# A change to a kernel

A Trainium2 kernel in raw Bass. Each change is traced through the code before it is run; then its result is given, and at the end why.

## The inputs

From the reference program:

~~~python
kernel_name = 'mk_gps_d1_gnn_r8_85a073'
~~~

The reference program's inputs, by name, type and shape:

~~~text
x: float32 [1250, 1024]
src: int32 [41250]
dst: int32 [41250]
L0_gnn_W: float32 [1024, 1024]
L0_gnn_b: float32 [1024]
L0_mix_Wq: float32 [1024, 1024]
L0_mix_bq: float32 [1024]
L0_mix_Wk: float32 [1024, 1024]
L0_mix_bk: float32 [1024]
L0_mix_Wv: float32 [1024, 1024]
L0_mix_bv: float32 [1024]
L0_mix_Wo: float32 [1024, 1024]
L0_mix_bo: float32 [1024]
L0_ffn_w1_w: float32 [512, 1024]
L0_ffn_w1_s: float32 [512]
L0_ffn_w2_w: float32 [512, 1024]
L0_ffn_w2_s: float32 [512]
L0_ffn_h1_w: float32 [512, 512]
L0_ffn_h1_s: float32 [512]
L0_ffn_h2_w: float32 [512, 512]
L0_ffn_h2_s: float32 [512]
L0_ffn_w3_w: float32 [1024, 512]
L0_ffn_w3_s: float32 [1024]
~~~

## The kernel

This version passes the check below. Parts that the changes do not touch are left out, as marked.

~~~python
from contextlib import ExitStack
import concourse.bass as bass
from concourse import mybir
F32 = mybir.dt.float32
F32R = mybir.dt.float32r
BF16 = mybir.dt.bfloat16
F16 = mybir.dt.float16
I32 = mybir.dt.int32
U16 = mybir.dt.uint16
I16 = mybir.dt.int16
ALU = mybir.AluOpType
ACT = mybir.ActivationFunctionType
AX = mybir.AxisListType
RMAX = bass.bass_isa.ReduceOp.max
P = 128
N = 1250
D = 1024
HID = 512
E = 41250
NT = -(-N // P)
KD = D // P
# ... lines 22 to 33 stand in the diff
WCOLS = WIN * NT
NWIN = NT * P // WIN
WPT = P // WIN
CHUNKS = [(0, 418), (418, 416), (834, 416)]
RING = 10
PHI_BUFS = 3
STAGE_A = 10
STAGE_B = 4
HI_ACT = 64
LO_POOL = 10
LO_DVE = 40
SECOND = 72
BY_HAND = (*range(66, 72), *range(74, 80))
LO_FIRST = (3, 5, 7)
WO_BUFS = 4
PH_BUFS = 3
XR_BUFS = 3
EXACT_COUNT = 4096
# ... lines 52 to 58 stand in the diff
EARLY = [(f, o, 369) for o in (512, 881) for f in range(KD)]
LATE = [(f, o, 256) for o in (256, 0) for f in range(KD)]
PIECES = EARLY + LATE
LATE_BUFS = 4
def pieces_of(t):
    return range(2 * t, 2 * t + 2) if t < len(EARLY) // 2 else range(0)
def pieces_before(t):
    return len(EARLY) + (0 if t >= 4 else KD if t >= 2 else 2 * KD)
def tile_of(i):
    return i if i < NT else MIX_ORDER[i - NT]
GATED = [(f, c) for c in (2, 1, 0) for f in range(2)] + [(2 + f, c) for c in range(3) for f in range(2)]
def rows(t):
    return min(P, N - t * P)
def units():
# ... lines 73 to 85 left out
    u += [("g1", f, c) for c in range(3) for f in range(KH)]
    u += [("g2", f, c) for c in range(3) for f in range(KH)]
    u += [("y", t, h) for t in range(NT) for h in range(2)]
    return {name: i for i, name in enumerate(u)}
# ... lines 90 to 94 left out
SLAB_END.update({M0 + KD - 1: UNIT["mix", 0, MIX_ORDER[-1]], A0 + KD - 1: UNIT["b", 1, 0], B0 + KD - 1: UNIT["b", 3, 2],
                 C0 + KH - 1: UNIT["g1", KH - 1, 2], D0 + KH - 1: UNIT["g2", KH - 1, 2]})
def windows_of(step):
    if 10 <= step < 37:
        return list(range(3 * (step - 10), min(3 * (step - 9), NWIN)))
# ... lines 100 to 102 left out
def tile_ended(step):
    return [w // WPT for w in windows_of(step) if w % WPT == WPT - 1]
def build(nc, x, src_cols, dst_cols, dst_rows, wslices, wo, bkv, bq, gb, bo, scales, w3s, out):
    with ExitStack() as ctx:
        def sb(name, shape, dt, where=ctx):
            return where.enter_context(nc.sbuf_tensor(name, shape, dt))
        def sem(name):
            return ctx.enter_context(nc.semaphore(name))
        PS = ctx.enter_context(nc.psum_tensor("PS", [P, 8, 512], F32))
# ... lines 112 to 121 left out
        cmx = sb("cmx", [P, 16], F32)
        stats = sb("stats", [P, 2, 12], F32)
        eps_sb = cmx[:, 15:16]
        mv = sb("mv", [P, 2, 2], F32)
        ln = sb("ln", [P, 2, 6], F32)
        big_i = sb("big_i", [P, 1], I32)
        more_i = sb("more_i", [P, 1], I32)
        bounds = sb("bounds", [P, 2 * NWIN], I32)
        with ExitStack() as r1:
            stage_x = sb("stage_x", [P, STAGE_A - STAGE_B, 512], F32, r1)
        wo_sb = sb("wo_sb", [P, WO_BUFS, 512], F32)
        ph_in = sb("ph_in", [P, PH_BUFS, 418], F32)
        with ExitStack() as r2:
# ... lines 135 to 147 stand in the diff
            kmin = sb("kmin", [P, 2, 256], F32, r2)
            kexp = sb("kexp", [P, 2, 256], F32, r2)
            phik = sb("phik", [P, 2, 256], F32, r2)
# ... lines 151 to 156 stand in the diff
        with ExitStack() as r2:
            m1 = sb("m1", [P, 2, KD, 512], F32R, r2)
            bo_sb = sb("bo_sb", [P, D], F32, r2)
        hid_t = sb("hid_t", [P, 2, KH, N], F32R)
        sb("pad2", [P, 2 * NT * 512 - 2 * KH * N], F32)
        with ExitStack() as r3:
            xrow = sb("xrow", [P, 2, D], F32, r3)
            xn = sb("xn", [P, 2, D], F32, r3)
# ... lines 165 to 175 stand in the diff
            kvb = sb("kvb", [P, 2, 512], F32, r3)
        with ExitStack() as r3:
            zblk = sb("zblk", [P, KD, P], F32, r3)
            qmin = sb("qmin", [P, 2, 418], F32, r3)
            qrel = sb("qrel", [P, 2, 418], F32, r3)
            rec = sb("rec", [P, 2, 418], F32, r3)
            phiq = sb("phiq", [P, PHI_BUFS, N], F32, r3)
        with ExitStack() as r3:
            ctu = sb("ctu", [P, 2, NT, P], U16, r3)
            cf = sb("cf", [P, 2, NT, P], F32R, r3)
            clo = sb("clo", [P, NT, P], F32R, r3)
            xh = sb("xh", [P, 2, 512], F32, r3)
            gt = sb("gt", [P, 512], F32, r3)
            gb_sb = sb("gb_sb", [P, 2, 512], F32, r3)
# ... lines 190 to 201 left out
        w_hi = sem("w_hi")
        w_ready = sem("w_ready")
        w_used = sem("w_used")
        consts = sem("consts")
        edges_in = sem("edges_in")
        small_in = sem("small_in")
        x_in = [sem(f"x_in{i}") for i in range(2)]
        kvb_in = [sem(f"kvb_in{i}") for i in range(2)]
        var_ready = sem("var_ready")
        std_ready = sem("std_ready")
        rstd_ready = sem("rstd_ready")
        xn_ready = sem("xn_ready")
        tr_done = sem("tr_done")
# ... lines 215 to 220 stand in the diff
        keys_got = [sem(f"keys_got{i}") for i in range(NT)]
        kcur_ready = sem("kcur_ready")
        kmin_ready = sem("kmin_ready")
        kexp_ready = sem("kexp_ready")
        phik_ready = sem("phik_ready")
        ksum_ready = sem("ksum_ready")
        s_done = sem("s_done")
        st_ready = sem("st_ready")
        z_cleared = sem("z_cleared")
        onehot = sem("onehot")
        adj_done = sem("adj_done")
        cnt_ready = sem("cnt_ready")
        ct_ready = sem("ct_ready")
        csum_ready = sem("csum_ready")
        deg_done = sem("deg_done")
        ct_stored = [sem(f"ct_stored{i}") for i in range(2)]
        ex_ready = sem("ex_ready")
        ex_used = sem("ex_used")
        ex_added = sem("ex_added")
        qmin_ready = sem("qmin_ready")
        qact_ready = sem("qact_ready")
        phiq_ready = sem("phiq_ready")
        den_done = sem("den_done")
        den_read = sem("den_read")
        rec_ready = sem("rec_ready")
        phin_ready = sem("phin_ready")
        phin_stored = [sem(f"phin_stored{i}") for i in range(PHI_BUFS)]
        root_deg = sem("root_deg")
        deg_copied = sem("deg_copied")
        dinv_ready = sem("dinv_ready")
        cmx_ready = sem("cmx_ready")
        cmx_all = sem("cmx_all")
# ... lines 253 to 324 left out
            i = uses.index(n) + 1
            return [m for m in uses[i:i + 1] if not n < SECOND <= m or stage_slot(m) < STAGE_B]
        def weight_hi(eng, copy, n):
            k = slices[n]
            i = stage_slot(n)
            eng.wait_ge(stage_in[i], 16 * (stage_uses[i].index(n) + 1))
            if k >= RING:
                wait_released(eng, k - RING)
            copy(ring[:, slot(k), 0, :], stage_buf(n)).then_inc(w_hi, 1)
        def weight_lo(eng, n):
            k = slices[n]
            eng.wait_ge(w_hi, n + 1)
            if n:
# ... lines 338 to 343 stand in the diff
        @block.sync
        def _(sp):
            sp.dma_start(xrow[:, 0, :], xrows(x, 0)).then_inc(x_in[0], 16)
            sp.dma_start(xrow[:, 1, :], xrows(x, 1)).then_inc(x_in[1], 16)
            sp.dma_start(e_src[:], src_cols).then_inc(edges_in, 16)
            sp.dma_start(e_dst[:], dst_cols).then_inc(edges_in, 16)
            sp.dma_start(d_rows[0:ROWS_P], dst_rows).then_inc(edges_in, 16)
            for s in range(2):
                sp.dma_start(kvb[:, s, :], bkv[s:s + 1, :].to_broadcast([P, 512])).then_inc(kvb_in[s], 16)
            sp.dma_start(bq_sb[:], bq).then_inc(small_in, 16)
            sp.dma_start(scl[:], scales).then_inc(small_in, 16)
            for t in range(2, NT):
                sp.wait_ge(xn_ready, t - 1)
                sp.dma_start(xrow[0:rows(t), t % 2, :], xrows(x, t)).then_inc(x_in[t % 2], 16)
            def kvb_load(s):
                sp.wait_ge(s_done, (NT + 1) * (s - 1))
                sp.dma_start(kvb[:, s % 2, :], bkv[s:s + 1, :].to_broadcast([P, 512])).then_inc(kvb_in[s % 2], 16)
            def phin_store(f):
                sp.wait_ge(phin_ready, 3 * (f + 1))
                sp.dma_start(phin_d[f], phiq[:, f % PHI_BUFS, :]).then_inc(phin_stored[f % PHI_BUFS], 16)
            def keys_load(dt):
                if dt == 0:
                    sp.wait_ge(bounds_ready, 1)
                    sp.wait_ge(keys_ready, 1)
                if dt >= KEY_BUFS:
# ... lines 369 to 376 stand in the diff
                if step in (NT + 1, 2 * NT + 1):
                    kvb_load(step // NT + 1)
                for dt in (tile_ended(step - 1) if step >= 1 else []):
                    sp.wait_ge(ct_ready, dt + 1)
                    sp.dma_start(ct_d[dt], ctile[:, dt % 2].rearrange("p a b -> p (a b)")).then_inc(ct_stored[dt % 2], 16)
                    if dt + KEY_BUFS < NT:
                        keys_load(dt + KEY_BUFS)
                if step >= 40 and (step - 40) % 3 == 2 and (step - 40) // 3 >= 1:
                    phin_store((step - 40) // 3 - 1)
            phin_store(KD - 1)
            for b in range(PHI_BUFS):
                sp.wait_ge(phin_stored[b], 16 * len(range(b, KD, PHI_BUFS)))
            for b in range(2):
# ... lines 390 to 418 left out
            sp.dma_start(gb_sb[:].rearrange("p a b -> p (a b)"), gb.to_broadcast([P, D])).then_inc(gb_in, 16)
# ... lines 420 to 428 left out
            for i in range(2 * NT):
# ... lines 430 to 440 left out
                if i == 2 * NT - 1:
# ... lines 442 to 446 left out
                    sp.dma_start(bo_sb[:], bo.to_broadcast([P, D])).then_inc(bo_in, 16)
# ... lines 448 to 458 left out
            sp.dma_start(w3s_sb[:], w3s.to_broadcast([P, D])).then_inc(w3s_in, 16)
            for j, t in enumerate(MIX_ORDER):
# ... lines 461 to 484 left out
        def _(pool):
            chain = [0]
            def link(ins):
                chain[0] += 1
                ins.then_inc(pool_chain, 1)
                pool.wait_ge(pool_chain, chain[0])
# ... lines 491 to 495 left out
            nc.gpsimd.affine_select(out=ident[:], in_=ident[:], compare_op=ALU.not_equal, fill=1.0, base=0,
                                    pattern=[[-1, P]], channel_multiplier=1).then_inc(consts, 1)
# ... lines 498 to 505 left out
                for m in loads_freed_by(n):
                    pool.wait_ge(w_ready, n + 1)
                    load(m)
            for n in range(KD):
                weights(n)
            link(nc.gpsimd.memset(eps_sb, DEN_EPS))
            nc.gpsimd.memset(ones[:], 1.0).then_inc(consts, 1)
            nc.gpsimd.memset(st_blk[:], 0.0).then_inc(consts, 1)
            nc.gpsimd.iota(iota_i[:], [[1, WCOLS]], base=0, channel_multiplier=0).then_inc(consts, 1)
            nc.gpsimd.iota(d_id[:, 0, :], [[1, ROWS_T]], base=1, channel_multiplier=ROWS_T,
                           allow_small_or_imprecise_dtypes=True).then_inc(consts, 1)
            nc.gpsimd.iota(d_id[:, 1, :], [[-1, ROWS_T]], base=int(BIG), channel_multiplier=-ROWS_T,
                           allow_small_or_imprecise_dtypes=True).then_inc(consts, 1)
            nc.gpsimd.iota(thr[:], [[WIN, NWIN]], base=0, channel_multiplier=0,
# ... lines 520 to 525 stand in the diff
                weights(n)
            pool.wait_ge(cmx_ready, 1)
            nc.gpsimd.partition_all_reduce(cmx[:, 12:13], cmx[:, 11:12], P, RMAX).then_inc(cmx_all, 1)
            for n in range(42, HI_ACT - 6):
                weights(n)
            def ctu_load(t):
                if t >= 2:
                    pool.wait_ge(clo_ready, t - 1)
                pool.dma_start(ctu[:, t % 2].rearrange("p a b -> p (a b)"), ct_d[t]).then_inc(ctu_in[t % 2], 16)
            for b in range(PHI_BUFS):
                pool.wait_ge(phin_stored[b], 16 * len(range(b, KD, PHI_BUFS)))
            for b in range(2):
                pool.wait_ge(ct_stored[b], 16 * NT // 2)
# ... lines 539 to 553 left out
        def _(act):
# ... lines 555 to 578 left out
            def adj_out(w):
                dt, j = divmod(w, WPT)
# ... lines 581 to 635 left out
            def sums_out():
                act.wait_ge(s_done, sums_of(39))
                for g in range(2):
                    o = slice(64 * g, 64 * g + 64)
# ... lines 640 to 738 left out
            for i, (f, c) in enumerate(GATED):
# ... lines 740 to 754 left out
            for g in range(2):
                for i in range(12):
                    c, f = divmod(i, KH)
                    o, n = CHUNKS[c]
                    u = UNIT[("g1", "g2")[g], f, c]
# ... lines 760 to 771 left out
        def _(dve):
            chain = [0]
            def link(ins):
                chain[0] += 1
                ins.then_inc(dve_chain, 1)
                dve.wait_ge(dve_chain, chain[0])
            def ln_stats(i):
# ... lines 779 to 784 left out
                dve.tensor_scalar(ln[0:r, i % 2, 0:1], mv[0:r, i % 2, 1:2], LN_EPS, None,
                                  ALU.add).then_inc(var_ready, 1)
            def newton(v, root, y, tmp, tmp2, last):
                link(dve.reciprocal(y, root))
                link(dve.tensor_tensor(tmp, y, y, ALU.mult))
                link(dve.tensor_tensor(tmp2, tmp, v, ALU.mult))
                link(dve.tensor_scalar(tmp, tmp2, -0.5, 1.5, ALU.mult, ALU.add))
                return dve.tensor_tensor(last, y, tmp, ALU.mult)
            def ln_finish(i):
# ... lines 794 to 798 left out
                link(dve.tensor_scalar(t3, y, y, v, ALU.mult, ALU.mult))
                link(dve.tensor_scalar(t3, t3, -0.5, 1.5, ALU.mult, ALU.add))
                link(dve.tensor_scalar(out, y, t3, None, ALU.mult))
                dve.tensor_scalar(shift, mv[0:r, i % 2, 0:1], out, -1.0, ALU.mult, ALU.mult).then_inc(rstd_ready, 1)
            def transposed_lo(i):
                t = tile_of(i)
                for g in range(2):
                    dve.wait_ge(tr_hi, 2 * i + g + 1)
                    o = slice(t * P, t * P + rows(t))
                    dve.tensor_tensor(act_t[:, 1, 4 * g:4 * g + 4, o],
                                      PS[:, 5 + g, :].rearrange("p (a b) -> p a b", a=4)[:, :, 0:rows(t)],
                                      act_t[:, 0, 4 * g:4 * g + 4, o].bitcast(F32), ALU.subtract).then_inc(tr_lo, 1)
            def edge_keys():
                dve.wait_ge(edges_in, 48)
                dve.wait_ge(consts, 7)
                link(dve.tensor_scalar(e_hi[:], e_src[:], 7, None, ALU.logical_shift_right))
                link(dve.tensor_scalar(e_src[:], e_src[:], P - 1, None, ALU.bitwise_and))
                link(dve.tensor_copy(keys[:, :, 0], e_src[:]))
                dve.scalar_tensor_tensor(keys[:, :, 1], e_dst[:], float(NT), e_hi[:], ALU.mult, ALU.add).then_inc(keys_ready, 1)
                dve.wait_ge(keys_ready, 1)
            def edge_constants():
                link(dve.memset(key_off[:, :, 0], 0.0))
                link(dve.tensor_scalar(key_off[:, :, 1], thr[:], float(-NT), None, ALU.mult))
                link(dve.tensor_copy(iota_c[:], iota_i[:]))
                for j in range(2):
                    link(dve.tensor_copy(iota_2[:, :, j], iota_i[:]))
                link(dve.tensor_copy(ident_u[:], ident[:]))
            def edge_ranges():
                a = slice(0, ROWS_P)
                link(dve.memset(smax[:], 0.0))
                link(dve.tensor_reduce(d_rng[a, 0, :], d_rows[a], AX.X, ALU.min))
                link(dve.tensor_reduce(d_rng[a, 1, :], d_rows[a], AX.X, ALU.max))
                link(dve.tensor_scalar(d_rng[a, 0, :], d_rng[a, 0, :], 1.0 - WIN, None, ALU.add))
                edge_score(0)
            def edge_scores():
                edge_score(1)
                edge_score(2)
            def edge_score(t):
                a = slice(0, ROWS_P)
                lo, hi = score[a, 0, :, t], score[a, 1, :, t]
                link(dve.tensor_scalar(lo, thr[a], d_rng[a, 0, t:t + 1], None, ALU.is_ge))
                link(dve.scalar_tensor_tensor(lo, thr[a], d_rng[a, 1, t:t + 1], lo, ALU.is_le, ALU.mult))
                link(dve.tensor_scalar(hi, lo, d_id[a, 0, t:t + 1], None, ALU.mult))
                link(dve.tensor_scalar(lo, lo, d_id[a, 1, t:t + 1], None, ALU.mult))
            def edge_most():
                a = slice(0, ROWS_P)
                dve.tensor_reduce(smax[a].rearrange("p (a b) -> p a b", a=2), score[a], AX.X, ALU.max).then_inc(score_ready, 1)
# ... lines 846 to 857 stand in the diff
                return dve.value_load(bounds[0:1, NWIN + w:NWIN + w + 1], min_val=0, max_val=NCH + 1)
# ... lines 859 to 867 stand in the diff
                dt, j = divmod(w, WPT)
                b = w % OH_BUFS
                if w >= OH_BUFS:
                    dve.wait_ge(adj_done, w - OH_BUFS + 1)
                if j == 0:
                    group_keys(dt)
                def pairs(k, n):
                    return k.rearrange("p (a b) -> p a b", b=2).unsqueeze(2).to_broadcast([P, PAIRS, n, 2])
                def count(n):
                    return iota_2[:, 0:n, :].unsqueeze(1).to_broadcast([P, PAIRS, n, 2])
                dve.tensor_tensor(oh_src[:, b], count(P), pairs(kcur[:, dt % 2, j, 0], P), ALU.is_equal)
# ... lines 879 to 885 stand in the diff
                        end = end_chunk(w)
                        to = ctile[:, dt % 2, :, j * WIN:(j + 1) * WIN]
                        with dve.If(end > first + STATIC_CHUNKS):
# ... lines 889 to 895 stand in the diff
                                dve.reg_add(trips, trips, 1)
                                dve.wait_ge(ex_used, dve.snap(trips))
                                dve.tensor_tensor(to, to, PS[:, 7, EX_COL:EX_COL + WCOLS].rearrange("p (a b) -> p b a", a=WIN),
                                                  ALU.add).then_inc(ex_added, 1)
                                dve.wait_ge(ex_added, dve.snap(trips))
            def count_tile(dt, more):
                dve.wait_ge(cnt_ready, WPT * (dt + 1))
                extra_counts(dt, more)
                c = ctile[:, dt % 2, dt, :]
                dve.tensor_tensor(c, c, ident_u[:], ALU.add).then_inc(ct_ready, 1)
                dve.wait_ge(ct_ready, dt + 1)
                if dt >= 2:
                    dve.wait_ge(deg_done, dt - 1)
                link(dve.tensor_tensor(cadd[:, 0:5], ctile[:, dt % 2, 0:5], ctile[:, dt % 2, 5:10], ALU.add))
                link(dve.tensor_tensor(cadd[:, 5:7], cadd[:, 0:2], cadd[:, 2:4], ALU.add))
                link(dve.tensor_tensor(cadd[:, 7], cadd[:, 5], cadd[:, 6], ALU.add))
                dve.tensor_tensor(csum[:, dt % 2, :], cadd[:, 7], cadd[:, 4], ALU.add).then_inc(csum_ready, 1)
                dve.wait_ge(csum_ready, dt + 1)
                link(dve.tensor_reduce(cmx[:, dt:dt + 1], csum[:, dt % 2, :], AX.X, ALU.max))
            dve.wait_ge(x_in[0], 16)
            ln_stats(0)
            ln_finish(0)
            dve.wait_ge(x_in[1], 16)
            ln_stats(1)
            transposed_lo(0)
            weight_lo(dve, LO_FIRST[0])
            ln_finish(1)
            for n in LO_FIRST[1:]:
                weight_lo(dve, n)
            dve.wait_ge(x_in[0], 32)
            ln_stats(2)
            edge_parts = {1: edge_keys, 2: edge_constants, 3: edge_ranges, 4: edge_scores, 5: edge_most, 8: edge_bounds}
            dve_more = None
            for step in range(40):
                s, t = divmod(step, NT)
                r = rows(t)
                b = step % 2
                if step < 9:
                    transposed_lo(step + 1)
                if step == 0:
                    ln_finish(2)
                if step in edge_parts:
                    edge_parts[step]()
                u = UNIT["kv", s, t]
                wait_full(dve, u)
                dve.wait_ge(kvb_in[s % 2], 16 * (s // 2 + 1))
                link(dve.tensor_tensor(kb[0:r, b, :], PS[0:r, bank(u), 0:256], kvb[0:r, s % 2, 0:256], ALU.add))
                dve.tensor_scalar(kmin[0:r, b, :], kb[0:r, b, :], 0.0, None, ALU.min).then_inc(kmin_ready, 1)
                if step < 7:
                    dve.wait_ge(x_in[(step + 3) % 2], 16 * ((step + 3) // 2 + 1))
# ... lines 946 to 952 stand in the diff
                if step >= 2:
                    dve.wait_ge(s_done, sums_of(step - 2))
                dve.scalar_tensor_tensor(phik[0:r, b, :], kb[0:r, b, :], 0.0, kexp[0:r, b, :],
                                         ALU.max, ALU.add).then_inc(phik_ready, 1)
                dve.wait_ge(phik_ready, step + 1)
                z = ksum[0:r, 256 * s:256 * s + 256]
                if t == 0:
                    dve.tensor_copy(z, phik[0:r, b, :]).then_inc(ksum_ready, 1)
                else:
                    dve.tensor_tensor(z, z, phik[0:r, b, :], ALU.add).then_inc(ksum_ready, 1)
                if step < 7:
                    dve.wait_ge(ksum_ready, step + 1)
                    ln_finish(step + 3)
# ... lines 966 to 975 left out
                for dt in (tile_ended(step - 1) if step >= 1 else []):
                    count_tile(dt, dve_more)
                if step == 38:
                    link(dve.tensor_reduce(cmx[:, 11:12], cmx[:, 0:NT], AX.X, ALU.max))
                    dve.tensor_copy(cmx[:, 13:14], cmx[:, 11:12]).then_inc(cmx_ready, 1)
# ... lines 981 to 991 left out
            def q_min(i):
# ... lines 993 to 996 left out
                dve.tensor_scalar(qmin[:, i % 2, 0:n], PS[:, bank(u), 0:n], bq_sb[:, f:f + 1], 0.0,
                                  ALU.add, ALU.min).then_inc(qmin_ready, 1)
            def q_add(i):
# ... lines 1000 to 1005 left out
                dve.tensor_tensor(phiq[:, f % PHI_BUFS, o:o + n], qmin[:, i % 2, 0:n], qrel[:, i % 2, 0:n],
                                  ALU.add).then_inc(phiq_ready, 1)
# ... lines 1008 to 1011 left out
            def den_apply(i):
# ... lines 1013 to 1016 left out
                dve.tensor_tensor(phiq[:, f % PHI_BUFS, o:o + n], phiq[:, f % PHI_BUFS, o:o + n], rec[:, i % 2, 0:n],
                                  ALU.mult).then_inc(phin_ready, 1)
# ... lines 1019 to 1026 left out
            dve.tensor_copy(big_i[:], cmx[:, 12:13]).then_inc(big_ready, 1)
            def h_lo(half, t):
# ... lines 1029 to 1031 left out
                dve.scalar_tensor_tensor(h_rows(half, 1, t), as_rows(PS[0:r, bank(u), :], half), dinv[0:r, t:t + 1],
                                         h_rows(half, 0, t).bitcast(F32), ALU.mult, ALU.subtract).then_inc(acc_free[bank(u)], 1)
            def c_lo(t):
# ... lines 1035 to 1037 left out
                dve.tensor_tensor(clo[:], ctu[:, t % 2], cf[:, t % 2].bitcast(F32), ALU.subtract).then_inc(clo_ready, 1)
            def agg_out(i):
# ... lines 1040 to 1046 left out
                dve.scalar_tensor_tensor(gt[0:r, :], PS[0:r, bank(u), :], dinv[0:r, t:t + 1], gb_sb[0:r, half, :],
                                         ALU.mult, ALU.add).then_inc(acc_free[bank(u)], 1)
                wait_read(dve, u)
                dve.scalar_tensor_tensor(a, gt[0:r, :], 0.0, a, ALU.max, ALU.add).then_inc(x1_ready, 1)
# ... lines 1051 to 1060 left out
            def m_lo(half, p):
# ... lines 1062 to 1067 left out
                dve.tensor_tensor(to, PS[:, bank(u), :], hi.bitcast(F32), ALU.subtract).then_inc(acc_free[bank(u)], 1)
            for p in range(KD):
                m_lo(0, p)
            def ph_rest(i):
                f, o, n = PIECES[i]
                dve.wait_ge(ph_hi, i + 1)
                dve.tensor_tensor(act_t[:, 1, f, o:o + n], piece_in(i),
                                  act_t[:, 0, f, o:o + n].bitcast(F32), ALU.subtract).then_inc(ph_lo, 1)
# ... lines 1076 to 1082 left out
            def mix_bias(j):
# ... lines 1084 to 1086 left out
                link(dve.tensor_tensor(xr[0:r, b, :], xr[0:r, b, :], bo_sb[0:r, :], ALU.add))
            def mix_out(half, j):
# ... lines 1089 to 1094 left out
                dve.tensor_tensor(a, PS[0:r, bank(u), :], a, ALU.add).then_inc(acc_free[bank(u)], 1)
# ... lines 1096 to 1123 left out
            for i, (f, c) in enumerate(GATED):
# ... lines 1125 to 1131 left out
                dve.scalar_tensor_tensor(hb[:, i % 2, 0:n], PS[:, bank(ub), 0:n], scl[:, 1, f:f + 1],
                                         sil[:, i % 2, 0:n], ALU.mult, ALU.mult).then_inc(acc_free[bank(ub)], 1)
                dve.wait_ge(hid_hi, i + 1)
                dve.tensor_tensor(hid_t[:, 1, f, o:o + n], hb[:, i % 2, 0:n], hid_t[:, 0, f, o:o + n].bitcast(F32),
                                  ALU.subtract).then_inc(hid_lo, 1)
            for j in range(24):
# ... lines 1138 to 1140 left out
                u = UNIT[("g1", "g2")[g], f, c]
                to = hid_t if g else act_t
                dve.wait_ge(g_hi, j + 1)
                dve.tensor_tensor(to[:, 1, f, o:o + n], hb[:, i % 2, 0:n], to[:, 0, f, o:o + n].bitcast(F32),
                                  ALU.subtract).then_inc(g_lo, 1)
            dve.wait_ge(w3s_in, 16)
            for t in range(NT):
                r = rows(t)
                dve.wait_ge(y_in[t % XR_BUFS], 16 * (t // XR_BUFS + 1))
                for h in range(2):
                    u = UNIT["y", t, h]
                    wait_full(dve, u)
                    o = slice(512 * h, 512 * h + 512)
                    dve.tensor_tensor(xn2[0:r, h, 0:512], PS[0:r, bank(u), :], w3s_sb[0:r, o], ALU.mult).then_inc(acc_free[bank(u)], 1)
                    wait_read(dve, u)
                    dve.tensor_tensor(xr[0:r, t % XR_BUFS, o], xr[0:r, t % XR_BUFS, o], xn2[0:r, h, 0:512],
                                      ALU.add).then_inc(y_ready, 1)
        @block.tensor
        def _(pe):
# ... lines 1160 to 1163 left out
            def transpose_tile(i):
# ... lines 1165 to 1170 left out
                for g in range(2):
                    for j in range(4):
                        e = 4 * g + j
                        ins = pe.transpose(PS[:, 5 + g, j * P:j * P + r], src[0:r, i % 2, e * P:(e + 1) * P],
                                           ident[0:r, 0:r])
                    ins.then_inc(tr_done, 1)
            def node_rows(hl, k, t):
                return act_t[:, hl, k, t * P:t * P + rows(t)]
            def gemm_rows(u, t, k0, first, last, fresh=False):
                b = open_unit(u)
                out_ap = PS[0:rows(t), b, :]
                for k in range(KD):
# ... lines 1183 to 1186 left out
                    if first:
# ... lines 1188 to 1190 left out
                    ins = pe.matmul(out_ap, node_rows(0, k, t), ring[:, slot(k0 + k), 1, :], start=False, stop=(k == KD - 1))
                    if last and k < KD - 1:
                        ins.then_inc(w_used, 1)
                ins.then_inc(acc_full, 1)
            def kv_sum(step):
# ... lines 1196 to 1199 left out
                for p in range(2):
                    o = 256 * (s % 2) + P * p
                    ins = pe.matmul(PS[:, 3 + s // 2, o:o + P], vt[0:r, step % 2, P * p:P * (p + 1)],
                                    phik[0:r, step % 2, P * p:P * (p + 1)], start=(t == 0 and p == 0),
                                    stop=False, skip_group_check=True)
                ins.then_inc(s_done, 1)
                if t == NT - 1:
                    pe.wait_ge(ksum_ready, step + 1)
                    pe.wait_ge(kvb_in[s % 2], 16 * (s // 2 + 1))
                    for p in range(2):
                        o = 256 * (s % 2) + P * p
                        ins = pe.matmul(PS[:, 3 + s // 2, o:o + P], kvb[:, s % 2, 256 + P * p:256 + P * (p + 1)],
                                        ksum[:, 256 * s + P * p:256 * s + P * (p + 1)], start=False,
                                        stop=True, skip_group_check=True)
                    ins.then_inc(s_done, 1)
            trips = pe.alloc_register("extra_trips_pe")
            pe.reg_mov(trips, 0)
            def window(w):
                b = 5 + w % 2
                o = w % OH_BUFS
                pe.wait_ge(onehot, w + 1)
                if w >= 2:
                    pe.wait_ge(cnt_ready, w - 1)
                for j in range(STATIC_CHUNKS):
                    ins = pe.matmul(PS[:, b, 0:WCOLS], oh_src[:, o, j // 2, :, j % 2], oh_dst[:, o, j // 2, :, j % 2],
# ... lines 1225 to 1231 stand in the diff
                        with pe.If(end > first + STATIC_CHUNKS):
                            with pe.Fori(first + STATIC_CHUNKS, end, EXTRA_CHUNKS):
                                pe.reg_add(trips, trips, 1)
                                pe.wait_ge(ex_ready, pe.snap(trips))
                                for k in range(EXTRA_CHUNKS):
                                    ins = pe.matmul(PS[:, 7, EX_COL:EX_COL + WCOLS], ex_src[:, k, :], ex_dst[:, k, :],
                                                    start=(k == 0), stop=(k == EXTRA_CHUNKS - 1))
                                ins.then_inc(ex_used, 1)
            def degree(dt, more):
                extra_counts(dt, more)
                pe.wait_ge(csum_ready, dt + 1)
                pe.matmul(PS[0:rows(dt), 7, dt:dt + 1], csum[:, dt % 2, 0:rows(dt)], ones[:, 0:1],
                          start=True, stop=True).then_inc(deg_done, 1)
            pe_more = None
            pe.wait_ge(consts, 1)
            transpose_tile(0)
            for step in range(40):
                s, t = divmod(step, NT)
                if 1 <= step < 9:
# ... lines 1251 to 1257 stand in the diff
                    window(w)
                if step >= 1:
                    kv_sum(step - 1)
                for w in counted[2:]:
                    window(w)
                for dt in (tile_ended(step - 2) if step >= 2 else []):
                    degree(dt, pe_more)
            def key_sums():
                kv_sum(39)
                pe.wait_ge(consts, 2)
                pe.wait_ge(ksum_ready, 40)
                for i in range(2):
                    u = UNIT["z", i]
                    b = open_unit(u)
                    for j in range(4):
                        ins = pe.matmul(PS[:, b, P * j:P * (j + 1)], ksum[:, P * (4 * i + j):P * (4 * i + j + 1)], ones[:],
                                        start=True, stop=True)
                    ins.then_inc(acc_full, 1)
            def gemm_cols(u, f, c, k0, nk, x_t, first, last):
# ... lines 1277 to 1279 left out
                for k in range(nk):
                    if first:
# ... lines 1282 to 1285 left out
                    ins = pe.matmul(out_ap, w[1], x_t[:, 0, k, o:o + n], start=False, stop=(k == nk - 1))
                    if last and k < nk - 1:
                        ins.then_inc(w_used, 1)
                ins.then_inc(acc_full, 1)
# ... lines 1290 to 1325 left out
            pe_big = pe.value_load(big_i[0:1, 0:1], min_val=0, max_val=2 * E)
            for t in range(NT):
                for half in range(2):
# ... lines 1329 to 1340 left out
                    with pe.If(pe_big > EXACT_COUNT):
# ... lines 1342 to 1349 left out
            def mix(half, t):
# ... lines 1351 to 1353 left out
                for k in range(KD):
# ... lines 1355 to 1357 left out
                    ins = pe.matmul(out_ap, node_rows(0, k, t), m[1], start=False, stop=(k == KD - 1))
                    if half == 0 and t == MIX_ORDER[-1] and k < KD - 1:
                        ins.then_inc(w_used, 1)
                ins.then_inc(acc_full, 1)
            for p in range(KD):
                wait_read(pe, UNIT["m", 0, p])
            for j, t in enumerate(MIX_ORDER):
# ... lines 1365 to 1377 left out
            for i, (f, c) in enumerate(GATED):
# ... lines 1379 to 1385 left out
            for g in range(2):
                for c in range(3):
# ... lines 1388 to 1391 left out
                    for f in range(KH):
                        gemm_cols(UNIT[("g1", "g2")[g], f, c], f, c, (C0, D0)[g], KH, act_t if g else hid_t,
                                  c == 0 and f == 0, c == 2 and f == KH - 1)
            for t in range(NT):
                pe.wait_ge(g_lo, 12 + KH * (1 + sum(t * P + rows(t) > CHUNKS[c][0] for c in (1, 2))))
                for h in range(2):
# ... lines 1398 to 1400 left out
                    for k in range(KH):
# ... lines 1402 to 1407 left out
                        ins = pe.matmul(out_ap, lhs[0], ring[:, s, 1, :], start=False, stop=(k == KH - 1))
                    ins.then_inc(acc_full, 1)
_OUT = ((N, D), "float32")
def kernel(**inputs):
# ... lines 1412 to 1416 left out
    kv = [np.concatenate([wk[:, 256 * s:256 * s + 256], wv[:, 256 * s:256 * s + 256]], 1) for s in range(4)]
    slabs = kv + [wq[:, :512], wq[:, 512:], g["L0_gnn_W"][:, :512], g["L0_gnn_W"][:, 512:]]
    w3 = g["L0_ffn_w3_w"].T
    w1, w2 = g["L0_ffn_w1_w"].T, g["L0_ffn_w2_w"].T
    slabs += [np.concatenate([w1[:, 256 * s:256 * s + 256], w2[:, 256 * s:256 * s + 256]], 1) for s in range(2)]
    slabs += [g["L0_ffn_h1_w"].T, g["L0_ffn_h2_w"].T, w3[:, :512], w3[:, 512:]]
    wslices = np.concatenate([s.reshape(-1, P, 512) for s in slabs])
    src = np.zeros(NCH_PAD * P, np.int32)
    dst = np.full(NCH_PAD * P, NEVER, np.int32)
    src[:E] = g["src"]
    dst[:E] = g["dst"]
    bk, bv = g["L0_mix_bk"], g["L0_mix_bv"]
    a = {
# ... lines 1430 to 1436 stand in the diff
        "bq": g["L0_mix_bq"].reshape(KD, P).T,
        "gb": g["L0_gnn_b"].reshape(1, D),
        "bo": g["L0_mix_bo"].reshape(1, D),
        "scales": np.stack([g[f"L0_ffn_{n}_s"].reshape(KH, P).T for n in ("w1", "w2", "h1", "h2")], 1),
        "w3s": g["L0_ffn_w3_s"].reshape(1, D),
    }
    nc = _bacc.Bacc("TRN2", target_bir_lowering=False, num_devices=1, dynamic_dma_scratch_size=8192)
    arrays, args = {}, []
    for name, v in a.items():
        v = np.ascontiguousarray(v)
        arrays[f"in_{name}_dram"] = v
        args.append(nc.dram_tensor(f"in_{name}_dram", v.shape, mybir.dt.from_np(v.dtype), kind="ExternalInput").ap())
    args.append(nc.dram_tensor("out_0_dram", _OUT[0], F32, kind="ExternalOutput").ap())
# ... lines 1450 to 1452 left out
~~~

## The check

Each version is built for the chip and then run in the instruction-level simulator with its race detector on. The run must end, and the outputs must be finite and agree with the reference within bounds. A version can fail by a data race, a semaphore race, a deadlock, NaN or inf, wrong values, a read of memory that it has not written, or a refusal by the build. The simulator fills memory that was never written with NaN and refuses most reads of bytes that still belong to an earlier tile.

## Change 1, to the kernel above

~~~diff
--- before.py
+++ after.py
@@ -22,12 +22,14 @@
 KH = HID // P
 HALF = 512
 NCH = -(-E // P)
-ROWS_P, ROWS_T = 108, 3
+ROWS_P, ROWS_T = 108, 6
+GRAIN = P // 2
 NCH_PAD = 336
-STATIC_CHUNKS = 4
+STATIC_CHUNKS = 5
+SLOTS = 6
 EXTRA_CHUNKS = 2
 EX_COL = 64
-PAIRS = STATIC_CHUNKS // 2
+PAIRS = SLOTS // 2
 OH_BUFS = 3
 KEY_BUFS = 4
 WIN = 16
@@ -52,7 +54,7 @@
 LN_EPS = 1e-5
 DEN_EPS = 1e-6
 NEVER = 2000
-BIG = 400.0
+BIG = 700.0
 KV0, Q0, G0, M0, A0, B0, C0, D0, E0 = 0, 32, 48, 64, 72, 80, 88, 92, 96
 NSLICE = 104
 MIX_ORDER = [4, 5, 6, 7, 8, 9, 3, 2, 1, 0]
@@ -135,13 +137,13 @@
             oh_src = sb("oh_src", [P, OH_BUFS, PAIRS, P, 2], BF16, r2)
             oh_dst = sb("oh_dst", [P, OH_BUFS, PAIRS, WCOLS, 2], BF16, r2)
             iota_2 = sb("iota_2", [P, WCOLS, 2], I16, r2)
-            kraw = sb("kraw", [P, KEY_BUFS, WPT, STATIC_CHUNKS, 2], F32, r2)
+            kraw = sb("kraw", [P, KEY_BUFS, WPT, SLOTS, 2], F32, r2)
             key_off = sb("key_off", [P, NWIN, 2], I16, r2)
             ex_src = sb("ex_src", [P, EXTRA_CHUNKS, P], BF16, r2)
             ex_dst = sb("ex_dst", [P, EXTRA_CHUNKS, WCOLS], BF16, r2)
             ctile = sb("ctile", [P, 2, NT, P], U16, r2)
             keys = sb("keys", [P, NCH_PAD, 2], F32, r2)
-            kcur = sb("kcur", [P, 2, WPT, 2, STATIC_CHUNKS], I16, r2)
+            kcur = sb("kcur", [P, 2, WPT, 2, SLOTS], I16, r2)
             cadd = sb("cadd", [P, 8, P], U16, r2)
             kb = sb("kb", [P, 2, 256], F32, r2)
             vt = sb("vt", [P, 2, 256], F32, r2)
@@ -151,6 +153,8 @@
             ksum = sb("ksum", [P, D], F32, r2)
             iota_c = sb("iota_c", [P, WCOLS], F16, r2)
             ident_u = sb("ident_u", [P, P], U16, r2)
+            first_p = sb("first_p", [P, NWIN], F32, r2)
+            ex_mask = sb("ex_mask", [P, EXTRA_CHUNKS], F32, r2)
             csum = sb("csum", [P, 2, P], F32, r2)
         with ExitStack() as r2:
             hs = sb("hs", [P, 2, NT, 512], F32R, r2)
@@ -165,11 +169,11 @@
             e_src = sb("e_src", [P, NCH_PAD], I32, r3)
             e_dst = sb("e_dst", [P, NCH_PAD], I32, r3)
             e_hi = sb("e_hi", [P, NCH_PAD], I32, r3)
-            d_rows = sb("d_rows", [P, ROWS_T, P], I32, r3)
+            d_rows = sb("d_rows", [P, ROWS_T, GRAIN], I32, r3)
             d_rng = sb("d_rng", [P, 2, ROWS_T], F32, r3)
             d_id = sb("d_id", [P, 2, ROWS_T], F32, r3)
             thr = sb("thr", [P, NWIN], F32, r3)
-            score = sb("score", [P, 2, NWIN, ROWS_T], F32, r3)
+            score = sb("score", [P, 2, NWIN, ROWS_T], F16, r3)
             smax = sb("smax", [P, 2 * NWIN], F32, r3)
             sall = sb("sall", [P, 2 * NWIN], F32, r3)
             iota_i = sb("iota_i", [P, WCOLS], I32, r3)
@@ -215,6 +219,7 @@
         tr_hi = sem("tr_hi")
         tr_lo = sem("tr_lo")
         score_ready = sem("score_ready")
+        cidx_ready = sem("cidx_ready")
         bounds_max = sem("bounds_max")
         bounds_ready = sem("bounds_ready")
         keys_ready = sem("keys_ready")
@@ -338,6 +343,8 @@
                 eng.wait_ge(w_ready, n)
             eng.tensor_tensor(ring[:, slot(k), 1, :], stage_buf(n),
                               ring[:, slot(k), 0, :].bitcast(F32), ALU.subtract).then_inc(w_ready, 1)
+        low_first = smax[:, NWIN:].bitcast(I32)
+        cidx = e_hi[:].bitcast(F32)
         def xrows(d, t):
             return d[t * P:t * P + rows(t), :]
         block = ctx.enter_context(nc.Block())
@@ -369,8 +376,10 @@
                     sp.wait_ge(kcur_ready, dt - KEY_BUFS + 1)
                 for j in range(WPT):
                     w = WPT * dt + j
-                    first = sp.value_load(bounds[0:1, w:w + 1], min_val=0, max_val=NCH)
-                    sp.dma_start(kraw[:, dt % KEY_BUFS, j], keys[:, bass.ds(first, STATIC_CHUNKS), :]).then_inc(keys_got[dt], 16)
+                    for h, firsts in enumerate((low_first, bounds)):
+                        first = sp.value_load(firsts[0:1, w:w + 1], min_val=0, max_val=NCH)
+                        o = slice(GRAIN * h, GRAIN * h + GRAIN)
+                        sp.dma_start(kraw[o, dt % KEY_BUFS, j], keys[o, bass.ds(first, SLOTS), :]).then_inc(keys_got[dt], 16)
             for dt in range(KEY_BUFS):
                 keys_load(dt)
             for step in range(64):
@@ -520,6 +529,9 @@
                            allow_small_or_imprecise_dtypes=True).then_inc(consts, 1)
             for n in range(KD):
                 reload(n)
+            pool.wait_ge(keys_ready, 1)
+            nc.gpsimd.iota(cidx, [[1, NCH_PAD]], base=0, channel_multiplier=0,
+                           allow_small_or_imprecise_dtypes=True).then_inc(cidx_ready, 1)
             pool.wait_ge(score_ready, 1)
             nc.gpsimd.partition_all_reduce(sall[:], smax[:], P, RMAX).then_inc(bounds_max, 1)
             for n in range(8, 42):
@@ -846,12 +858,21 @@
             def edge_bounds():
                 dve.wait_ge(bounds_max, 1)
                 link(dve.tensor_scalar(smax[:, 0:NWIN], sall[:, 0:NWIN], -1.0, BIG, ALU.mult, ALU.add))
-                link(dve.tensor_scalar(smax[:, 0:NWIN], smax[:, 0:NWIN], float(NCH), None, ALU.min))
-                link(dve.tensor_copy(bounds[:, 0:NWIN], smax[:, 0:NWIN]))
-                link(dve.tensor_copy(bounds[:, NWIN:], sall[:, NWIN:]))
-                link(dve.tensor_tensor(smax[:, 0:NWIN], sall[:, NWIN:], smax[:, 0:NWIN], ALU.subtract))
-                link(dve.tensor_reduce(cmx[:, 14:15], smax[:, 0:NWIN], AX.X, ALU.max))
-                dve.tensor_scalar(more_i[:], cmx[:, 14:15], 0.0, None, ALU.max).then_inc(bounds_ready, 1)
+                g0, g1 = smax[:, 0:NWIN], sall[:, NWIN:]
+                link(dve.tensor_scalar(g0, g0, float(2 * NCH), None, ALU.min))
+                link(dve.tensor_tensor(smax[:, NWIN:], g1, g0, ALU.subtract))
+                link(dve.tensor_reduce(cmx[:, 14:15], smax[:, NWIN:], AX.X, ALU.max))
+                link(dve.tensor_scalar(more_i[:], cmx[:, 14:15], 0.0, None, ALU.max))
+                link(dve.tensor_copy(bounds[:, 0:NWIN], g0))
+                link(dve.tensor_scalar(low_first, g0, 1.0, None, ALU.add))
+                link(dve.tensor_scalar(bounds[:, NWIN:], g1, 1.0, None, ALU.add))
+                link(dve.tensor_scalar(bounds[:], bounds[:], 1, None, ALU.logical_shift_right))
+                link(dve.tensor_scalar(low_first, low_first, 1, None, ALU.logical_shift_right))
+                for h, firsts in enumerate((low_first, bounds)):
+                    o = slice(GRAIN * h, GRAIN * h + GRAIN)
+                    link(dve.tensor_scalar(first_p[o], firsts[o, 0:NWIN], float(STATIC_CHUNKS), None, ALU.add))
+                dve.wait_ge(cidx_ready, 1)
+                dve.memset(cmx[:, 14:15], 0.0).then_inc(bounds_ready, 1)
             def first_chunk(w):
                 return dve.value_load(bounds[0:1, w:w + 1], min_val=0, max_val=NCH)
             def end_chunk(w):
@@ -859,9 +880,9 @@
             trips = dve.alloc_register("extra_trips")
             dve.reg_mov(trips, 0)
             def group_keys(dt):
-                dve.wait_ge(keys_got[dt], 16 * WPT)
+                dve.wait_ge(keys_got[dt], 32 * WPT)
                 dve.tensor_tensor(kcur[:, dt % 2], kraw[:, dt % KEY_BUFS].rearrange("p w c k -> p w k c"),
-                                  key_off[:, WPT * dt:WPT * (dt + 1), :].unsqueeze(3).to_broadcast([P, WPT, 2, STATIC_CHUNKS]),
+                                  key_off[:, WPT * dt:WPT * (dt + 1), :].unsqueeze(3).to_broadcast([P, WPT, 2, SLOTS]),
                                   ALU.add).then_inc(kcur_ready, 1)
                 dve.wait_ge(kcur_ready, dt + 1)
             def window(w):
@@ -879,7 +900,7 @@
                 dve.tensor_tensor(oh_dst[:, b], count(WCOLS), pairs(kcur[:, dt % 2, j, 1], WCOLS),
                                   ALU.is_equal).then_inc(onehot, 1)
             def extra_counts(dt, more):
-                with dve.If(more > STATIC_CHUNKS):
+                with dve.If(more > 2 * STATIC_CHUNKS):
                     for j in range(WPT):
                         w = WPT * dt + j
                         first = first_chunk(w)
@@ -889,7 +910,9 @@
                             with dve.Fori(first + STATIC_CHUNKS, end, EXTRA_CHUNKS) as c:
                                 for k in range(EXTRA_CHUNKS):
                                     at = bass.ds(c + k, 1)
-                                    dve.tensor_scalar(ex_src[:, k, :], iota_c[:, 0:P], keys[:, at, 0], None, ALU.is_equal)
+                                    link(dve.tensor_tensor(ex_mask[:, k:k + 1], cidx[:, at], first_p[:, w:w + 1], ALU.is_ge))
+                                    dve.tensor_scalar(ex_src[:, k, :], iota_c[:, 0:P], keys[:, at, 0], ex_mask[:, k:k + 1],
+                                                      ALU.is_equal, ALU.mult)
                                     ins = dve.tensor_scalar(ex_dst[:, k, :], iota_c[:], keys[:, at, 1], float(-WCOLS * w),
                                                             ALU.subtract, ALU.is_equal)
                                 ins.then_inc(ex_ready, 1)
@@ -946,7 +969,7 @@
                     ln_stats(step + 3)
                 if step == 10:
                     dve.wait_ge(bounds_ready, 1)
-                    dve_more = dve.value_load(more_i[0:1, 0:1], min_val=0, max_val=NCH + 1)
+                    dve_more = dve.value_load(more_i[0:1, 0:1], min_val=0, max_val=2 * NCH + 2)
                 for w in windows_of(step)[:1]:
                     window(w)
                 dve.wait_ge(kexp_ready, step + 1)
@@ -1225,7 +1248,7 @@
                                     start=(j == 0), stop=(j == STATIC_CHUNKS - 1))
                 ins.then_inc(adj_done, 1)
             def extra_counts(dt, more):
-                with pe.If(more > STATIC_CHUNKS):
+                with pe.If(more > 2 * STATIC_CHUNKS):
                     for w in range(WPT * dt, WPT * (dt + 1)):
                         first = pe.value_load(bounds[0:1, w:w + 1], min_val=0, max_val=NCH)
                         end = pe.value_load(bounds[0:1, NWIN + w:NWIN + w + 1], min_val=0, max_val=NCH + 1)
@@ -1251,7 +1274,7 @@
                     transpose_tile(step + 1)
                 if step == 10:
                     pe.wait_ge(bounds_ready, 1)
-                    pe_more = pe.value_load(more_i[0:1, 0:1], min_val=0, max_val=NCH + 1)
+                    pe_more = pe.value_load(more_i[0:1, 0:1], min_val=0, max_val=2 * NCH + 2)
                 gemm_rows(UNIT["kv", s, t], t, KV0 + KD * s, t == 0, t == NT - 1, s == 0)
                 counted = windows_of(step - 1) if step >= 1 else []
                 for w in counted[:2]:
@@ -1430,7 +1453,7 @@
         "x": g["x"],
         "src_cols": src.reshape(NCH_PAD, P).T,
         "dst_cols": dst.reshape(NCH_PAD, P).T,
-        "dst_rows": dst[:ROWS_P * ROWS_T * P].reshape(ROWS_P, ROWS_T, P),
+        "dst_rows": dst[:ROWS_P * ROWS_T * (P // 2)].reshape(ROWS_P, ROWS_T, P // 2),
         "wslices": wslices,
         "wo": wo.reshape(KD, P, D),
         "bkv": np.stack([np.concatenate([bk[256 * s:256 * s + 256], bv[256 * s:256 * s + 256]]) for s in range(4)]),
~~~

### Trace

1. Hunks in order.
- Constants: `ROWS_T` 3→6, `GRAIN` = 64, `STATIC_CHUNKS` 4→5, `SLOTS` = 6, `PAIRS` 2→3, `BIG` 400→700.
- Shapes: `oh_src`, `oh_dst` (through `PAIRS`), `kraw`, `kcur` grow. `first_p`, `ex_mask` are new. `d_rows` becomes [P, 6, 64]. `score` becomes F16 with six columns.
- Semaphore `cidx_ready`. Views `low_first` (second half of `smax` as I32) and `cidx` (`e_hi` as F32).
- `keys_load`: two half-partition DMAs per window into `keys_got[dt]`.
- Pool: waits `keys_ready`, writes `cidx`.
- `edge_bounds`: rewritten in half-chunk units.
- `group_keys`: waits `32 * WPT`.
- `extra_counts` on DVE: threshold doubled, a linked mask op inside the loop. On PE: threshold doubled.
- Value-load limits of `more_i`. Host layout of `dst_rows`.

2. Space in the key region. The sizes per partition are oh_src 4608, oh_dst 5760, iota_2 640, kraw 1536, key_off 320, ex_src 512, ex_dst 640, ctile 5120, keys 2688, kcur 384, cadd 2048, kb, vt, kmin, kexp and phik 2048 each, ksum 4096, iota_c 320, ident_u 256, first_p 320, ex_mask 8, csum 1024. The sum is 40520 bytes. `hs` over the same bytes takes 2·10·512·4 = 40960, so the region's maximum does not rise. `score` stays at 2·80·6·2 = 1920 bytes and `d_rows` at 1536. Space closes.

3. Host layout and grain numbers. 108·6·64 = 41472 edges, which is below 336·128 = 43008. Row p, column t is grain 6p+t. `d_id[:, 0]` is 1+6p+t and `d_id[:, 1]` is 700−(6p+t), with largest grain 647. All these integers are exact in F16. Numbering closes.

4. Who writes all six columns of `score`? `edge_score(t)` writes `score[a, 0, :, t]` and `score[a, 1, :, t]`, one t per call. The calls are `edge_score(0)` at the end of `edge_ranges`, and `edge_score(1)`, `edge_score(2)` in `edge_scores`. `edge_parts = {1: edge_keys, 2: edge_constants, 3: edge_ranges, 4: edge_scores, 5: edge_most, 8: edge_bounds}` names no other caller. No hunk touches these functions: the Pool hunk leaves an offset of +12 lines and the `edge_bounds` hunk begins at 846→858, still +12. Columns 0, 1 and 2 were all of them when `ROWS_T` was 3. Columns 3, 4 and 5 now have no writer.

5. Is that read? `edge_most` issues `dve.tensor_reduce(smax[a].rearrange(...), score[a], AX.X, ALU.max)`, which takes all of [108, 2, 80, 6]. For partition 0, window 0 it reads t = 0..5, three written and three not. Could an earlier tile's data stand there? `score` belongs to the first `r3` group, above the region shared by `hs`, `m1` and `hid_t`. The other `r3` groups use those bytes only in later phases. The bytes are therefore unwritten at step 5, and the read is certain on every schedule: it is straight-line code on DVE. The values would be NaN; even if a maximum dropped them, grains with t = 3..5 would be missing from every range.

6. Does something fail before DVE step 5? Pool's new `pool.wait_ge(keys_ready, 1)` needs DVE step 1, whose `edge_keys` increments it. Pool previously waited for `score_ready` (step 5) at the same place before weights 8 and up, so the new wait is an earlier one on the same path. `cidx` overwrites `e_hi` only after the last reader, the `scalar_tensor_tensor` that increments `keys_ready`. It closes. The F16 `score` operands with F32 pointer scalars suit DVE, which converts each at its own dtype.

7. `edge_bounds`. `g0` is clipped to 646, so `low_first` and `bounds` are at most 323, and 323+6 = 329 fits in `NCH_PAD` 336. `smax[:, NWIN:]` carries g1−g0, is reduced into `cmx[:, 14:15]`, and only then becomes `low_first`. Each op is linked, and SP waits `bounds_ready`. `first_p` is written for partitions 0–63 from `low_first` and 64–127 from `bounds`. Given valid scores the logic holds.

8. Key loads. Eight windows times two DMAs times 16 gives 256 = `32 * WPT`. The wait is for the full total, so partial counts of the DMAs sharing the semaphore cannot satisfy it; the Trainium skill warns in its DMA page that only the full increment means that the data landed. Slots 0..5 feed three pairs and PE reads j = 0..4. It closes.

9. The late life of `low_first`: SP reads it until about step 26. Its bytes lie under the third `phiq` buffer, near offset 24.3 KB of the group, and DVE writes `phiq` only after step 39, having waited on `keys_got[9]`. It closes.

10. The mask op in `extra_counts`: `link(dve.tensor_tensor(ex_mask...))` sits inside `dve.If` and `dve.Fori`. `link` raises `chain[0]` once when the code is built and waits for that static count. Does a skipped branch leave the count behind? Eight windows times two k values add 16 to `chain[0]` per tile, while the hardware increment happens only if the branch runs. The next outside call, `link(dve.tensor_tensor(cadd[:, 0:5], ...))` in the same `count_tile`, would then wait for 16 increments that never came. With the branch not taken, DVE hangs in the first `count_tile`. This is a second fault, met about step 13.

11. Weighing. Step 5 of DVE reads three unwritten score columns on every schedule. The static chain count inside a conditional would hang DVE later, after the first tile ends. The unwritten read comes first, and its effect would otherwise appear as NaN on the way to `bounds`. The forecast is a failure by a read of memory never written, in the `tensor_reduce` of `edge_most`.

Verdict before the run: it reads memory that it has not written, or goes out of bounds (chance of passing: 3 in 100).

### Result

The version read memory that it had not written, or went out of bounds.

~~~text
RuntimeError: Attempt to read data for sbuf tensor score (id: 62) accessed memory that's partially uninitialized
~~~

## Trying a fix

Step 4 names the missing writers of columns 3 to 5, and step 5 the read of `score` that the message reports as partially uninitialized. The repair must score every `t` below `ROWS_T`. Step 10's `link` in the DVE loop needs a count that follows iterations executed, so it is mended too.

~~~diff
--- before.py
+++ after.py
@@ -221,4 +221,5 @@
         score_ready = sem("score_ready")
         cidx_ready = sem("cidx_ready")
+        mask_ready = sem("mask_ready")
         bounds_max = sem("bounds_max")
         bounds_ready = sem("bounds_ready")
@@ -844,6 +845,6 @@
                 edge_score(0)
             def edge_scores():
-                edge_score(1)
-                edge_score(2)
+                for t in range(1, ROWS_T):
+                    edge_score(t)
             def edge_score(t):
                 a = slice(0, ROWS_P)
@@ -909,7 +910,12 @@
                         with dve.If(end > first + STATIC_CHUNKS):
                             with dve.Fori(first + STATIC_CHUNKS, end, EXTRA_CHUNKS) as c:
+                                dve.reg_add(trips, trips, 1)
                                 for k in range(EXTRA_CHUNKS):
                                     at = bass.ds(c + k, 1)
-                                    link(dve.tensor_tensor(ex_mask[:, k:k + 1], cidx[:, at], first_p[:, w:w + 1], ALU.is_ge))
+                                    ins = dve.tensor_tensor(ex_mask[:, k:k + 1], cidx[:, at], first_p[:, w:w + 1], ALU.is_ge)
+                                ins.then_inc(mask_ready, 1)
+                                dve.wait_ge(mask_ready, dve.snap(trips))
+                                for k in range(EXTRA_CHUNKS):
+                                    at = bass.ds(c + k, 1)
                                     dve.tensor_scalar(ex_src[:, k, :], iota_c[:, 0:P], keys[:, at, 0], ex_mask[:, k:k + 1],
                                                       ALU.is_equal, ALU.mult)
@@ -917,5 +923,4 @@
                                                             ALU.subtract, ALU.is_equal)
                                 ins.then_inc(ex_ready, 1)
-                                dve.reg_add(trips, trips, 1)
                                 dve.wait_ge(ex_used, dve.snap(trips))
                                 dve.tensor_tensor(to, to, PS[:, 7, EX_COL:EX_COL + WCOLS].rearrange("p (a b) -> p b a", a=WIN),
~~~

All six columns are written and linked before `edge_most` reads them. The loop adds one to `mask_ready` per executed trip, and `trips`, raised at the loop's start, equals that count there and at the later `ex_used` and `ex_added` waits; a skipped branch leaves nothing pending. SBUF stays unchanged and one semaphore is added. The remaining risks are the dynamic slice of the `cidx` view and faults in left-out lines or in the new half-chunk ranges that the first stop hid. Passing is likely. Chance of passing: 77 in 100.

The patched version passed the check.

The run confirms that all six columns are written before the reduce and that the new counts build and end cleanly; it was not run on a chip. The patch cures both faults: the scores are computed, and the mask wait follows executed trips. It gives up no part of the change. The mask hunk was not tested alone, and the message does not show whether the extra branch ran, so that path is not proven.

## Why change 1 failed

The deciding rule here, that a `tensor_reduce` may not read bytes never written, comes from the stated check. Before the change `ROWS_T` was 3, so the three literal calls covered the full width.

For step 10's fault the rule comes from the code: `link` counts at build time, while a semaphore rises only for instructions that execute.

A chip would be harmed too (not run). By the code, three of every six grains would be unscored, and leftover SBUF bytes would enter the maxima from which `bounds` is computed.

The trace in hindsight. The forecast was right. Steps 4 and 5 decided it.

Slips: step 7's "Each op is linked" misses the last `memset`, which carries `bounds_ready` instead. Step 9's "near offset 24.3 KB" is where `smax` starts; `low_first` starts 320 bytes later, still inside the third `phiq` buffer.

Step 9's "DVE writes `phiq` only after step 39" rests on left-out lines.

The first result settles the `score` read, not step 10's hang, which no run showed. Its count holds: 8 windows × 2 = 16 static chain steps per tile. The patched version lacks that fault: `mask_ready` is waited at the runtime count `trips`.

To carry over. When a dimension constant grows, find the calls that fill that dimension with literal indices and check that they cover the new size before any instruction reads the full width. When a helper that counts at build time is called inside a runtime branch or loop, check what its count becomes if the branch is skipped or the loop runs more than once.
